# A change to a kernel

A Trainium2 kernel in raw Bass. Each change is traced through the code before it is run; then its result is given, and at the end why.

## The inputs

From the reference program:

~~~python
kernel_name = 'mk_sandwich_d1_jaxref_r4_e9ebc0'
_drawn_inputs = setup_inputs
def setup_inputs(seed: int=0):
    np.random.seed(seed)
    _w = jnp.asarray
    def _L0_attn_setup():
        import jax, jax.numpy as jnp
        import numpy as np
        B, S, HIDDEN = (2, 512, 1024)
        TP = 2
        PART = HIDDEN // TP
        NUM_HEADS = 16 // TP
        HEAD_DIM = PART // NUM_HEADS
        MASKED_BIAS = -10000.0
        key = jax.random.key(seed)
        k_x, k_wq, k_bq, k_wo, k_bo = jax.random.split(key, 5)
        x = jax.random.normal(k_x, (B, S, HIDDEN), dtype=jnp.float32)
        w_qkv = jax.random.normal(k_wq, (3 * PART, HIDDEN), dtype=jnp.float32) * 0.02
        b_qkv = jax.random.normal(k_bq, (3 * PART,), dtype=jnp.float32) * 0.02
        w_o = jax.random.normal(k_wo, (HIDDEN, PART), dtype=jnp.float32) * 0.02
        b_o = jax.random.normal(k_bo, (HIDDEN,), dtype=jnp.float32) * 0.02
        return {'x': x, 'w_qkv': w_qkv, 'b_qkv': b_qkv, 'w_o': w_o, 'b_o': b_o}
    _L0_attn_in = _L0_attn_setup()
    def _L0_ffn_setup():
        import jax, jax.numpy as jnp
        import numpy as np
        RANKS = (8, 16, 32, 64)
        TOPK = 1
        SCALING = 1.0 / 4
        key = jax.random.key(seed)
        ks = jax.random.split(key, 7)
        D_IN, D_OUT, MAX_R, N_RANKS = (1024, 1024, 64, len(RANKS))
        B_, S_ = (4, 512)
        return {'hidden_states': jax.random.normal(ks[0], (B_, S_, D_IN), jnp.float32), 'W': jax.random.normal(ks[1], (D_OUT, D_IN), jnp.float32) * 0.02, 'b': jax.random.normal(ks[2], (D_OUT,), jnp.float32) * 0.02, 'A': jax.random.normal(ks[3], (MAX_R, D_IN), jnp.float32) * 0.02, 'B': jnp.zeros((D_OUT, MAX_R), jnp.float32) + jax.random.normal(ks[4], (D_OUT, MAX_R), jnp.float32) * 0.02, 'gate_w': jax.random.normal(ks[5], (N_RANKS, D_IN), jnp.float32) * 0.02, 'gate_b': jax.random.normal(ks[6], (N_RANKS,), jnp.float32) * 0.02}
    _L0_ffn_in = _L0_ffn_setup()
    _d = {'L0_attn_x': _L0_attn_in['x'], 'L0_attn_w_qkv': _L0_attn_in['w_qkv'], 'L0_attn_b_qkv': _L0_attn_in['b_qkv'], 'L0_attn_w_o': _L0_attn_in['w_o'], 'L0_attn_b_o': _L0_attn_in['b_o'], 'L0_ffn_W': _L0_ffn_in['W'], 'L0_ffn_b': _L0_ffn_in['b'], 'L0_ffn_A': _L0_ffn_in['A'], 'L0_ffn_B': _L0_ffn_in['B'], 'L0_ffn_gate_w': _L0_ffn_in['gate_w'], 'L0_ffn_gate_b': _L0_ffn_in['gate_b']}
    _x0 = _d['L0_attn_x']
    _d['L0_attn_x'] = jax.random.normal(jax.random.fold_in(jax.random.key(seed), 1), (8, 512, 1024), dtype=_x0.dtype)
    del _x0
    return _d
def setup_inputs(seed=0):
    import zlib
    import numpy as np
    out = dict(_drawn_inputs(seed))
    spreads = {}
    factors = {'L0_ffn_b': 3.238, 'L0_ffn_gate_b': 22.242}
    for name, (base, spread) in spreads.items():
        noise = np.random.default_rng([zlib.crc32(name.encode()), seed]).standard_normal(out[name].shape)
        drawn = base * np.exp(spread * noise) if base else spread * noise
        out[name] = jnp.asarray(drawn.astype(out[name].dtype))
    for name, factor in factors.items():
        out[name] = (out[name] * factor).astype(out[name].dtype)
    return out
~~~

## The kernel

This version passes the check below. Parts that the changes do not touch are left out, as marked.

~~~python
from collections import namedtuple
from contextlib import ExitStack
import concourse.bass as bass
from concourse import mybir
ALU = mybir.AluOpType
ACT = mybir.ActivationFunctionType
AX = mybir.AxisListType
F32 = mybir.dt.float32
F32R = mybir.dt.float32r
U32 = mybir.dt.uint32
P = 128
EPS = 1e-5
MASKED = -10000.0
Programs = namedtuple("Programs", "sync gpsimd vector scalar tensor last_transposes last_values last_low", defaults=(None,) * 3)
class Constants:
    def __init__(self, nc, ctx, NG, S):
        def sb(name, shape, dt):
            return ctx.enter_context(nc.sbuf_tensor(name, shape, dt))
# ... lines 19 to 24 left out
class Output:
    AHEAD = 4
    def __init__(self, nc, ctx, whole, S, D, PART, R, NAG):
        def sb(name, shape, dt, c=ctx):
            return c.enter_context(nc.sbuf_tensor(name, shape, dt))
        def sem(name):
            return whole.enter_context(nc.semaphore(name))
# ... lines 32 to 34 left out
        with ExitStack() as early:
            wo_raw = sb("wo_raw", [P, KV, D], F32, early)
# ... lines 37 to 42 left out
        with ExitStack() as early:
            wag_raw = sb("wag_raw", [P, KD, NAG], F32, early)
            B_raw = sb("B_raw", [P, D], F32, early)
# ... lines 46 to 52 left out
        with ExitStack() as early:
            self.z = sb("z", [P, D], F32, early)
            self.xs = [sb("xt0", [P, D], F32, early)]
# ... lines 56 to 64 left out
        row = [[36 + 5 * i + j for j in range(5)] for i in range(6)]
# ... lines 66 to 102 left out
        .rearrange("b p k t -> (b p) k t")
def attention_phase(nc, whole, x, wqkvT, bqk, bv, valsT, wl_late, vals_stored, ps_o, C, W, woT, bo, wagT, BT, gb):
    NB, S, D = x.shape
    E = wqkvT.shape[1]
    PART = E // 3
    HD = 64
    NH = PART // HD
    NPAIR = NH // 2
    KD = D // P
    NT = S // P
    assert NT == 4 and NH == 8 and S == 512
    PT_OFF = [0, 512, 896, 1152]
    PT_N = 1280
    PT_GROUP = [(0, 512), (512, 512), (1024, 256)]
    PT_BLOCKS = [(i, j, PT_OFF[j] + (i - j) * P) for j in range(NT) for i in range(j, NT)]
    S_OFF = {3: 0, 2: 512, 0: 896, 1: 1024}
    PS_OFF = {3: 0, 2: 512, 1: 1024, 0: 1408}
    FLOOR = [896, 1280, 1407]
    WITH_FLOOR = {3: (0, 512), 2: (512, 897), 1: (1024, 1281), 0: (1407, 1536)}
    LOW_AT, DIAGONAL_AT, ROOM = 10, 20, 26
    WHOLE, FIRST, SECOND = range(KD), range(KD // 2), range(KD // 2, KD)
    BETWEEN = [
        ([("v", 0, 0, WHOLE), ("v", 1, 0, WHOLE)], []),
        ([("v", 2, 0, WHOLE)], [("v", 3, 0, WHOLE)]),
        ([("k", 2, 0, FIRST)], [("k", 2, 0, SECOND)]),
        ([("q", 2, 0, FIRST)], [("q", 2, 0, SECOND)]),
        ([("k", 3, 0, FIRST)], [("k", 3, 0, SECOND)]),
        ([("q", 3, 0, FIRST), ("q", 3, 0, SECOND)], [("k", 0, 1, FIRST)]),
        ([("q", 0, 1, FIRST)], [("k", 0, 1, SECOND)]),
        ([("q", 0, 1, SECOND)], [("k", 1, 1, FIRST)]),
        ([("k", 1, 1, SECOND)], [("q", 1, 1, FIRST)]),
        ([("q", 1, 1, SECOND)], []),
    ]
    BETWEEN_LAST = [
        ([("v", 0, 0, WHOLE), ("v", 1, 0, WHOLE)], []),
        ([("v", 2, 0, WHOLE)], [("v", 3, 0, WHOLE)]),
        ([("k", 2, 0, WHOLE)], [("q", 2, 0, WHOLE)]),
        ([("k", 3, 0, WHOLE)], [("q", 3, 0, FIRST)]),
        ([("q", 3, 0, SECOND)], []),
    ]
    TURNED = {2: [(0, 0), None, (0, 1)], 3: [(1, 0), (1, 1), (2, 0)], 4: [(2, 1), (3, 0), (3, 1)]}
    X_SLOT = 5
    BARE = 6
    AHEAD = (1, 2, 3, 6, 7)
    BEHIND = 4
    SLOTS = len(BETWEEN)
    KEPT = KD - 2
    with ExitStack() as ctx:
        def sb(name, shape, dt, c=ctx):
            return c.enter_context(nc.sbuf_tensor(name, shape, dt))
        def sem(name):
            return whole.enter_context(nc.semaphore(name))
        wh_v = sb("wh_v", [P, KD, PART], F32R)
        wl_v = sb("wl_v", [P, KEPT, PART], F32R)
        with ExitStack() as shared:
            x3 = sb("x3", [P, 2, PART], F32, shared)
        wl_v_late = sb("wl_v_late", [P, KD - KEPT, PART], F32R)
        with ExitStack() as early:
            xs = sb("xs", [P, 3, D], F32, early)
        xs_words = sb("xs_words", [P, 3, D], F32R)
        wh = sb("wh", [P, KD, 2 * PART], F32R)
        wl = sb("wl", [P, KD, 2 * PART], F32R)
        xTh = sb("xTh", [P, KD, S], F32R)
        xTl = sb("xTl", [P, KD, S], F32R)
        kst, qst = [], []
        for i in range(2):
            kst.append(sb(f"kst{i}", [P, 2, 2, S], F32R))
            qst.append(sb(f"qst{i}", [P, 2, S], F32R))
        RAW = 5
        with ExitStack() as early:
            raw = sb("raw", [P, RAW, 2 * PART], F32, early)
# ... lines 174 to 182 stand in the diff
        bqk_s = sb("bqk_s", [P, 2 * NPAIR], F32)
        bv_s = sb("bv_s", [HD, NH], F32)
        stats = sb("stats", [P, NT, 12], F32)
        mv = sb("mv", [P, NT, 2], F32)
        var_eps = sb("var_eps", [P, NT], F32)
        rstd = sb("rstd", [P, NT], F32)
        nmean = sb("nmean", [P, NT], F32)
        shift0 = sb("shift0", [P, 1], F32)
        mone = sb("mone", [P, 1], F32)
        hold = sb("hold", [1, 15], F32)
        nm = sb("nm", [P, 2, 4], F32)
        acc = sb("acc", [P, 2, 4], F32)
        wm = sb("wm", [P, 2, 4], F32)
        cw = sb("cw", [P, 2, 4], F32)
        nwm = sb("nwm", [P, 2, 4], F32)
        den = sb("den", [P, 2, 4], F32)
        rden = sb("rden", [P, 2, 4], F32)
        wn = sb("wn", [P, 2, 4], F32R)
        ps_s = ctx.enter_context(nc.psum_tensor("ps_s", [P, 3 * 512], F32))
        ps_j = [ps_o[:, i, :] for i in range(2)]
        ps_t = [ctx.enter_context(nc.psum_tensor(f"ps_t{i}", [P, 512], F32)) for i in range(2)]
        ps_v = ctx.enter_context(nc.psum_tensor("ps_v", [P, 512], F32))
        x_landed = [sem(f"x_landed{i}") for i in range(NT)]
        w_landed = [sem(f"w_landed{i}") for i in range(RAW)]
        bias_landed = sem("bias_landed")
        consts = sem("consts")
        w_hi = sem("w_hi")
        w0_lo = sem("w0_lo")
# ... lines 211 to 216 stand in the diff
        xn_ready = sem("xn_ready")
        t_full = [sem(f"t_full{i}") for i in range(2)]
        t_hi = sem("t_hi")
        t_lo = sem("t_lo")
        x0_full = sem("x0_full")
        x0_hi = sem("x0_hi")
        x0_lo = sem("x0_lo")
        x_full = sem("x_full")
        x_raw = sem("x_raw")
        x_read = sem("x_read")
        x_hi_act = sem("x_hi_act")
        x_hi_pool = sem("x_hi_pool")
        x_lo_dve = sem("x_lo_dve")
        x_lo_pool = sem("x_lo_pool")
        wl_back = sem("wl_back")
        k_full = sem("k_full")
        k_high = sem("k_high")
        k_low = sem("k_low")
        q_full = sem("q_full")
        q_high = sem("q_high")
        q_low = sem("q_low")
        v_full = sem("v_full")
        v_high = sem("v_high")
        v_low = sem("v_low")
        vsum_ready = sem("vsum_ready")
        vsum_high = sem("vsum_high")
        vsum_low = sem("vsum_low")
        totals_full = sem("totals_full")
        totals_high = sem("totals_high")
        totals_low = sem("totals_low")
        k_dup = [sem(f"k_dup{i}") for i in range(2)]
        s_done = sem("s_done")
        held = sem("held")
        mask_done = sem("mask_done")
        nm_ready = sem("nm_ready")
        exp_done = sem("exp_done")
        cw_done = sem("cw_done")
        den_ready = sem("den_ready")
        rden_ready = sem("rden_ready")
        d_ready = sem("d_ready")
        p_begun = sem("p_begun")
        p_ready = sem("p_ready")
        p_moved = [sem(f"p_moved{i}") for i in range(2)]
        ident_turned = sem("ident_turned")
        pv_done = sem("pv_done")
        vlo_done = sem("vlo_done")
        vals_ready = sem("vals_ready")
        next_landed = [sem(f"next_landed{n}") for n in range(len(W.chunks))]
        next_hi = W.next_hi
        next_lo, next_lo_pool = W.next_lo, W.next_lo_pool
        HIGH_ROWS = [PT[:, PT_OFF[j]:PT_OFF[j] + (NT - j) * P] for j in range(NT)]
        LOW_ROWS = [PT[:, LOW_AT * P + PT_OFF[j]:LOW_AT * P + PT_OFF[j] + (NT - j) * P] for j in range(NT)]
        HIGH_GROUPS = [PT[:, o:o + n] for o, n in PT_GROUP]
        LOW_GROUPS = [PT[:, LOW_AT * P + o:LOW_AT * P + o + n] for o, n in PT_GROUP]
        DIAGONALS = [PT[:, (DIAGONAL_AT + 3 * q) * P:(DIAGONAL_AT + 3 * q + 3) * P] for q in range(2)]
        xf = x.rearrange("b s d -> (b s) d")
        vf = valsT.rearrange("b c t -> (b c) t")
        ident, mhalf, eps, vt = C.ident, C.mhalf, C.eps, C.vt
        VSUM_HIGH, VSUM_LOW = totals[:, 0:NH // 2, :], totals[:, NH // 2:, :]
        W_CHUNKS = [[k] for k in range(KD)] + [[k, k + 1] for k in range(0, KD, 2)]
        def wh_chunk(n):
            ks = W_CHUNKS[n]
            return wh[:, ks[0], :] if len(ks) == 1 else wh_v[:, ks[0]:ks[0] + 2, :]
        def wl_chunk(n):
            ks = W_CHUNKS[n]
            if len(ks) == 1:
                return wl[:, ks[0], :]
            return wl_v[:, ks[0]:ks[0] + 2, :] if ks[0] < KEPT else wl_v_late[:, :, :]
        def wl_values(k):
            return wl_v[:, k, :] if k < KEPT else wl_v_late[:, k - KEPT, :]
        def raw_chunk(n):
            return raw[:, n % RAW, :] if n < KD else raw[:, n % RAW, :].rearrange("p (k c) -> p k c", k=2)
        def x_half(t, b, g):
            cols = slice(g * PART, (g + 1) * PART)
# ... lines 291 to 301 left out
        def x0_bank(t, g):
            if t == 1:
                return ps_v if g else ps_s[:, 1024:1536]
            return ps_t[g] if t == 2 else ps_s[:, 512 * g:512 * g + 512]
        X_BANK = {(0, 0): 1, (0, 1): 1, (1, 0): 0, (1, 1): 0, (2, 1): 1, (3, 0): 1, (3, 1): 1}
        def x_bank(t, g):
            return ps_s[:, 0:512] if (t, g) == (2, 0) else ps_j[X_BANK[t, g]]
# ... lines 309 to 312 left out
        def turned(h, place):
            half = TURNED.get(h, [None] * 3)[place]
            return [] if half is None else [half]
        def between(table, h, part, b):
            return [(kind, p, b + ahead, ks) for kind, p, ahead, ks in table[h][part]]
        def sync(sp):
# ... lines 319 to 321 left out
            def dup_k(p, b):
                sp.wait_ge(k_low, 4 * b + p + 1)
                sp.dma_start(kst[p % 2][HD:P, 0, :, :].bitcast(F32), kst[p % 2][0:HD, 0, :, :].bitcast(F32)).then_inc(k_dup[p % 2], 16)
                sp.dma_start(kst[p % 2][0:HD, 1, :, :].bitcast(F32), kst[p % 2][HD:P, 1, :, :].bitcast(F32)).then_inc(k_dup[p % 2], 16)
# ... lines 326 to 328 left out
            def move_p(h, b):
                H, q = 8 * b + h, h % 2
                sp.wait_ge(p_begun, H + 1)
                sp.dma_start(p_words[:, q, 0:S_OFF[0]].bitcast(F32), pr[:, q, 0:S_OFF[0]]).then_inc(p_moved[q], 16)
                sp.wait_ge(p_ready, H + 1)
                sp.dma_start(p_words[:, q, S_OFF[0]:].bitcast(F32), pr[:, q, S_OFF[0]:]).then_inc(p_moved[q], 16)
            def store_vals(h, b):
                sp.wait_ge(vals_ready, 1 + 8 * b + h + 1)
                sp.dma_start(vf[bass.ds(b * PART + h * HD, HD), :], vt[0:HD, :]).then_inc(vals_stored, 16)
# ... lines 338 to 437 left out
        def gpsimd(pool):
# ... lines 439 to 470 left out
            def normalise(h, b):
                q = h % 2
                pool.drain()
                for i in reversed(range(NT)):
                    at = pr[:, q, S_OFF[i]:S_OFF[i] + (i + 1) * P]
# ... lines 476 to 517 left out
            def tile_residual(n):
                pool.wait_ge(W.x_landed[0], 16 * (n + 1))
                for half in range(2):
                    pool.wait_ge(W.z_done, 2 + 2 * n + half + 1)
                    cols = slice(PART * half, PART * half + PART)
# ... lines 523 to 558 left out
            for i in range(NT):
                pool.memset(cnt[:, i:i + 1], float(S - (i + 1) * P)).then_inc(consts, 1)
            pool.memset(wm[:, :, :], 0.0).then_inc(consts, 1)
            pool.memset(ones[:, :].bitcast(F32), 1.0).then_inc(consts, 1)
# ... lines 563 to 572 left out
            for t in range(NT):
# ... lines 574 to 579 left out
        def vector(dve):
# ... lines 581 to 608 left out
            def q_lo(p, b):
                dve.wait_ge(q_high, 4 * b + p + 1)
                for s in range(2):
                    own, other = (slice(0, HD), slice(HD, P)) if s == 0 else (slice(HD, P), slice(0, HD))
                    last = dve.scalar_tensor_tensor(
                        out=qst[p % 2][other, s, :], in0=q_bank(p, b)[own, :], scalar=bqk_s[own, p:p + 1],
                        in1=qst[p % 2][own, s, :].bitcast(F32), op0=ALU.add, op1=ALU.subtract)
                last.then_inc(q_low, 1)
            def k_lo(p, b):
                dve.wait_ge(k_high, 4 * b + p + 1)
                for s in range(2):
                    own = slice(0, HD) if s == 0 else slice(HD, P)
                    last = dve.scalar_tensor_tensor(
                        out=kst[p % 2][own, s, 1, :], in0=k_bank(p, b)[own, :],
                        scalar=bqk_s[own, NPAIR + p:NPAIR + p + 1],
                        in1=kst[p % 2][own, s, 0, :].bitcast(F32), op0=ALU.add, op1=ALU.subtract)
                last.then_inc(k_low, 1)
            def v_lo(t, b):
                dve.wait_ge(v_high, 4 * b + t + 1)
                if t > 0:
                    dve.wait_ge(v_low, 4 * b + t)
                    done = dve.tensor_tensor(vt[:, :], ps_j[t % 2][:, :], vt[:, :], ALU.add)
                    if t == NT - 1:
                        done.then_inc(vsum_ready, 1)
                dve.tensor_tensor(v[:, t, :, HD:2 * HD], ps_j[t % 2][:, :].rearrange("p (h c) -> p h c", h=NH),
                                  v[:, t, :, 0:HD].bitcast(F32), ALU.subtract).then_inc(v_low, 1)
# ... lines 635 to 638 left out
            def totals_lo(b):
                dve.wait_ge(totals_high, b + 1)
                dve.tensor_tensor(totals[:, :, HD:2 * HD], ps_t[1][:, :].rearrange("p (h c) -> p h c", h=NH),
                                  totals[:, :, 0:HD].bitcast(F32), ALU.subtract).then_inc(totals_low, 1)
            def scores_mask(h, b):
# ... lines 644 to 648 left out
                diag = ps_s[:, 384:1536].rearrange("p (i c) -> p i c", c=384)[:, :, 0:P]
                dve.copy_predicated(diag, m.unsqueeze(1).to_broadcast([P, 3, P]),
                                    masked[:, :].unsqueeze(1).to_broadcast([P, 3, P])).then_inc(mask_done, 1)
                dve.copy_predicated(ps_s[:, PS_OFF[0]:PS_OFF[0] + P], m, masked[:, :].to_broadcast([P, P])).then_inc(mask_done, 1)
            def scores_most(h, b):
                H, q = 8 * b + h, h % 2
                dve.wait_ge(mask_done, len(FLOOR) + 2 * H + 2)
                for i in range(NT):
                    lo, hi = WITH_FLOOR[i]
                    last = dve.tensor_reduce(nm[:, q, i:i + 1], ps_s[:, lo:hi], AX.X, ALU.max, negate=True)
# ... lines 659 to 665 left out
            def vals_sum(h, b):
# ... lines 667 to 669 left out
                dve.scalar_tensor_tensor(out=vt[0:HD, :], in0=ps_v[0:HD, :], scalar=bv_s[:, h:h + 1],
                                         in1=vt[HD:P, :], op0=ALU.add, op1=ALU.add).then_inc(vals_ready, 1)
# ... lines 672 to 679 left out
            def tile_out(n, half, statistics=True):
                cols = slice(PART * half, PART * half + PART)
# ... lines 682 to 703 left out
            def tile_low():
                for g in range(2):
                    dve.wait_ge(W.x2_hi, g + 1)
                    dve.tensor_tensor(W.x2Tl[0][:, 4 * g:4 * g + 4, :],
                                      ps_s[:, 512 * g:512 * g + 512].rearrange("p (k t) -> p k t", k=4),
# ... lines 709 to 853 left out
                vals_sum(6, b)
                p_lo(7, 2, b)
                next_low(W.wag[4])
                next_low(W.wag[5])
                next_low(W.wag[6])
                product_statistics(2)
                vals_sum(7, b)
                tile_statistics(1)
            def split_w(n):
                dve.wait_ge(w_hi, n + 1)
                dve.tensor_tensor(wl_chunk(n), raw_chunk(n), wh_chunk(n).bitcast(F32), ALU.subtract)\
                    .then_inc(w_ready, 1)
            for t in range(3):
                layernorm_stats(t, 0)
            layernorm_stats(3, 0)
            for t in range(NT):
                x0_low(t)
            for n in range(1, KD + 2):
                split_w(n)
            dve.wait_ge(bias_landed, 32)
            dve.wait_ge(consts, 15)
            for at in FLOOR:
                dve.memset(ps_s[:, at:at + 1], MASKED).then_inc(mask_done, 1)
            k_lo(0, 0)
            q_lo(0, 0)
            for n in range(KD + 2, len(W_CHUNKS)):
                split_w(n)
            k_lo(1, 0)
            q_lo(1, 0)
            with dve.Fori(0, NB - 1) as b:
                body(b)
            last_body(NB - 1)
        def scalar(act):
            def normalise_x0():
                act.wait_ge(x0_shift, 1)
                for g in range(2):
                    act.activation(x_half(0, 0, g), x_half(0, 0, g), ACT.Identity, scale=rstd[:, 0:1], bias=shift0[:, :])\
                        .then_inc(x0_first, 1)
            def x0_high(t):
                for g in range(2):
                    act.wait_ge(x0_full, 2 * t + g + 1)
                    act.activation(x_place(xTh, t, g), x0_bank(t, g)[:, :].rearrange("p (k t) -> p k t", k=4), ACT.Copy)\
                        .then_inc(x0_hi, 1)
            def x_back(t, g, b):
                act.wait_ge(x_full, 8 * b - 7 + 2 * t + g)
                act.activation(x_half(t, b, g), x_bank(t, g)[:, :], ACT.Copy).then_inc(x_raw, 1)
            def x_high(g, b):
                if g == 0:
                    act.wait_ge(x_read, b)
                else:
                    act.wait_ge(q_full, 4 * b)
                for t in range(4 if g == 0 else 2):
                    act.wait_ge(x_raw, 8 * b - 7 + 2 * t + g)
                    act.activation(x_place(xTh, t, g), x_turned(t, b, g), ACT.Copy).then_inc(x_hi_act, 1)
            def p_hi(h, g, b):
                n = PT_GROUP[g][1] // P
                act.wait_ge(t_full[g % 2], 8 * b + h + 1 if g == 1 else 2 * (8 * b + h) + g // 2 + 1)
                act.activation(HIGH_GROUPS[g], ps_t[g % 2][:, 0:n * P].rearrange("p (n c) -> p n c", n=n), ACT.Copy)\
                    .then_inc(t_hi, 1)
            def vsum_hi(b):
                act.wait_ge(vsum_ready, b + 1)
                act.activation(VSUM_HIGH, vt[:, :].rearrange("p (h c) -> p h c", h=NH // 2), ACT.Copy)\
                    .then_inc(vsum_high, 1)
            def totals_hi(b):
                act.wait_ge(totals_full, b + 1)
                act.activation(totals[:, :, 0:HD], ps_t[1][:, :].rearrange("p (h c) -> p h c", h=NH), ACT.Copy)\
                    .then_inc(totals_high, 1)
            def q_hi(p, b):
                act.wait_ge(q_full, 4 * b + p + 1)
                for s in range(2):
                    own = slice(0, HD) if s == 0 else slice(HD, P)
# ... lines 925 to 930 stand in the diff
                    own = slice(0, HD) if s == 0 else slice(HD, P)
                    last = act.activation(kst[p % 2][own, s, 0, :], k_bank(p, b)[own, :], ACT.Identity,
                                          bias=bqk_s[own, NPAIR + p:NPAIR + p + 1])
                last.then_inc(k_high, 1)
            def v_hi(t, b):
                act.wait_ge(v_full, 4 * b + t + 1)
                if t == 0:
                    act.wait_ge(vals_stored, 16 + 16 * 8 * b)
                    act.activation(vt[:, :], ps_j[0][:, :], ACT.Copy)
                act.activation(v[:, t, :, 0:HD], ps_j[t % 2][:, :].rearrange("p (h c) -> p h c", h=NH), ACT.Copy)\
                    .then_inc(v_high, 1)
            def exps(h, b):
                H, q = 8 * b + h, h % 2
                act.wait_ge(nm_ready, H + 1)
                act.activation(wm[:, q, 0:3], nm[:, q, 0:3], ACT.Exp, bias=masked[:, :])
                for i in range(NT):
                    n = (i + 1) * P
                    last = act.activation(pr[:, q, S_OFF[i]:S_OFF[i] + n], ps_s[:, PS_OFF[i]:PS_OFF[i] + n], ACT.Exp,
                                          bias=nm[:, q, i:i + 1], accum_out=acc[:, q, i:i + 1])
                last.then_inc(exp_done, 1)
            def vals_lo_part(h, b):
                H = 8 * b + h
                act.wait_ge(pv_done, H + 3)
                act.wait_ge(vals_ready, 1 + H)
                act.activation(vt[HD:P, :], ps_v[HD:P, :], ACT.Copy).then_inc(vlo_done, 1)
            def next_high(n):
                what, _, raw_place, hi, _ = W.chunks[n]
                act.wait_ge(next_landed[n], 32 if what == "B" else 16)
                act.activation(hi, raw_place, ACT.Copy).then_inc(next_hi, 1)
            def tile_vals_high(n):
                act.wait_ge(W.v_landed[n % 2], 16 * (n // 2 + 1))
                if n >= 2:
                    act.wait_ge(W.o_full, 2 * n - 2)
                act.activation(W.vh[:, n % 2, :, :], W.vraw[:, n % 2, :, :], ACT.Copy).then_inc(W.v_hi, 1)
            def tile_norm(out_, in_, c, row, done, n=0):
                act.wait_ge(W.ln_ready[c], n + 1)
                if n > 0:
                    act.wait_ge(W.x1_done, 2 * n + 2)
                for half in range(2):
                    cols = slice(PART * half, PART * half + PART)
                    act.activation(out_[:, cols], in_[:, cols], ACT.Identity, scale=W.rstd[row], bias=W.shift[row])\
                        .then_inc(done, 1)
            def tile_high():
                for g in range(2):
                    act.wait_ge(W.x2_full, 2 + g + 1)
                    act.activation(W.x2Th[0][:, 4 * g:4 * g + 4, :],
                                   ps_s[:, 512 * g:512 * g + 512].rearrange("p (k t) -> p k t", k=4), ACT.Copy)\
                        .then_inc(W.x2_hi, 1)
            def body(b):
                n = b + 1
                exps(0, b)
                v_hi(0, b)
                v_hi(1, b)
                exps(1, b)
                v_hi(2, b)
                p_hi(0, 0, b)
                p_hi(0, 1, b)
                v_hi(3, b)
                vsum_hi(b)
                p_hi(0, 2, b)
                totals_hi(b)
                x_back(0, 0, n)
                exps(2, b)
                p_hi(1, 0, b)
                p_hi(1, 1, b)
                vals_lo_part(0, b)
                x_back(0, 1, n)
                k_hi(2, b)
                p_hi(1, 2, b)
                x_back(1, 0, n)
                p_hi(2, 0, b)
# ... lines 1002 to 1115 left out
            def split_w(n):
                act.wait_ge(w_landed[n % RAW], 16 * (n // RAW + 1))
                act.activation(wh_chunk(n), raw_chunk(n), ACT.Copy).then_inc(w_hi, 1)
            act.wait_ge(consts, 15)
            act.activation(C.ident_words[:, :], ident[:, :], ACT.Copy).then_inc(ident_turned, 1)
# ... lines 1121 to 1143 left out
        def values(pe, h, b):
# ... lines 1145 to 1149 left out
            for j in range(NT):
                for rows in (HIGH_ROWS[j], LOW_ROWS[j]):
                    pe.matmul(ps_v[:, j * P:], v[:, j, h, :], rows, start=(j == 0 and rows is HIGH_ROWS[0]), stop=False,
                              skip_group_check=True)
            if h > 0:
                value_totals_spread(pe, h, b)
        def value_totals_spread(pe, h, b):
            H = 8 * b + h
            pe.wait_ge(d_ready, H + 1)
            pe.matmul(ps_v[:, 0:3 * P], totals[:, h, :], DIAGONALS[h % 2], start=False, stop=True,
                      skip_group_check=True).then_inc(pv_done, 1)
        def value_totals(pe, b):
            pe.wait_ge(vsum_low, b + 1)
            pe.wait_ge(t_lo, 3 * 8 * b + 2)
            for part in (VSUM_HIGH, VSUM_LOW):
                last = pe.matmul(ps_t[1][:, :], ones[:, 0:1].to_broadcast([P, P]), part.rearrange("p h c -> p (h c)"),
                                 start=(part is VSUM_HIGH), stop=(part is VSUM_LOW))
            last.then_inc(totals_full, 1)
        def transpose_p(pe, h, g, b, moved=False):
# ... lines 1169 to 1181 left out
            for i, j, at in PT_BLOCKS:
                if o <= at < o + n:
# ... lines 1184 to 1186 left out
                    else:
                        last = pe.transpose(place, pr[:, h % 2, first:first + P], ident[:, :])
# ... lines 1189 to 1193 left out
        def tensor(pe):
# ... lines 1195 to 1230 left out
            def bank_free(kind, p, b, last):
                if kind == "k":
                    if p == 3 and not last:
                        pe.wait_ge(x_raw, 8 * b + 4)
                    elif p == 2:
                        pe.wait_ge(v_low, 4 * b + 3)
                    else:
                        pe.wait_ge(k_low, 4 * b + p)
                elif p == 2 and not last:
                    pe.wait_ge(x_raw, 8 * b + 2)
                elif p == 2:
                    pe.wait_ge(v_low, 4 * b + 4)
                elif p == 3 and not last:
                    pe.wait_ge(x_raw, 8 * b + 8)
                else:
                    pe.wait_ge(q_low, 4 * b + p)
            def project(kind, p, b, ks, last=False):
                ps = (k_bank if kind == "k" else q_bank)(p, b)
                first = isinstance(b, int) and b == 0 and p < 2
                if 0 in ks and not first:
                    bank_free(kind, p, b, last)
                c = (kind == "k") * PART + p * P
                if (kind, p) == ("k", 0) and not first:
                    if ks[0] in (0, 4):
                        pe.wait_ge(x_hi_act, 6 * b - (2 if ks[0] == 0 else 0))
                    if ks[0] == 4:
                        pe.wait_ge(x_hi_pool, 2 * b)
                    for w, xT in ((wh, xTh), (wl, xTh), (wh, xTl)):
                        if xT is xTl and ks[0] in (0, 4):
                            pe.wait_ge(x_lo_dve, 8 + 3 * b - (1 if ks[0] == 0 else 0))
                            pe.wait_ge(x_lo_pool, 5 * b - (3 if ks[0] == 0 else 0))
                        for k in ks:
                            done = pe.matmul(ps[:, :], w[:, k, c:c + P], xT[:, k, :],
                                             start=(k == 0 and w is wh and xT is xTh),
                                             stop=(k == KD - 1 and xT is xTl), skip_group_check=True)
                else:
                    for k in ks:
                        for w, xT in ((wh, xTh), (wh, xTl), (wl, xTh)):
                            done = pe.matmul(ps[:, :], w[:, k, c:c + P], xT[:, k, :],
                                             start=(k == 0 and w is wh and xT is xTh), stop=(k == KD - 1 and w is wl),
                                             skip_group_check=True)
                if KD - 1 in ks:
                    done.then_inc(k_full if kind == "k" else q_full, 1)
                elif KD // 2 - 1 in ks and (kind, p) == ("q", 3):
                    done.then_inc(x_read, 1)
            def chunk(k, w, xT, first=0, last=S):
                for kind, ps in (("k", ps_j[0]), ("q", ps_j[1])):
                    c = (kind == "k") * PART
                    done = pe.matmul(ps[:, first:last], w[:, k, c:c + P], xT[:, k, first:last],
                                     start=(k == first == 0 and w is wh and xT is xTh),
                                     stop=(k == KD - 1 and w is wl), skip_group_check=True)
                    if k == KD - 1 and w is wl:
                        done.then_inc(k_full if kind == "k" else q_full, 1)
            def project_v(t, b, ks):
                if 0 not in ks:
                    pass
                elif t == 0:
                    pe.wait_ge(wl_back, 16 * b + 16)
                    pe.wait_ge(k_low, 4 * b + 2)
                elif t == 1:
                    pe.wait_ge(q_low, 4 * b + 2)
                else:
                    pe.wait_ge(v_low, 4 * b + t - 1)
                for k in ks:
                    w_high = wh_v[:, k, :]
                    for xT, w in ((xTh, w_high), (xTh, wl_values(k)), (xTl, w_high)):
                        done = pe.matmul(ps_j[t % 2][:, :], xT[:, k, t * P:(t + 1) * P], w,
                                         start=(k == 0 and xT is xTh and w is w_high), stop=(k == KD - 1 and xT is xTl))
                if KD - 1 in ks:
                    done.then_inc(v_full, 1)
            def scores(h, b, behind=False):
# ... lines 1302 to 1318 stand in the diff
                    pe.wait_ge(W.v_ready, n + 1)
                    if n == 0:
                        pe.wait_ge(next_lo, W.KV - 1)
                        pe.wait_ge((k_low, q_low)[half], 4 * NB)
                    else:
                        pe.wait_ge(W.y_done, 2 * n - 1 + half)
                for k in ks:
                    if (n, half, k) == (0, 0, W.KV - 1):
                        pe.wait_ge(next_lo_pool, 1)
                    for a, w in ((W.vh, W.woh), (W.vh, W.wol), (W.vl, W.woh)):
                        done = pe.matmul(ps_j[half][:, :], a[:, n % 2, k, :], w[:, k, PART * half:PART * half + PART],
                                         start=(k == 0 and a is W.vh and w is W.woh), stop=(k == W.KV - 1 and a is W.vl))
                if ks[-1] == W.KV - 1:
                    done.then_inc(W.o_full, 1)
            def transpose_tile():
                pe.wait_ge(exp_done, 8 * NB)
                for g in range(2):
                    pe.wait_ge(W.x2n_ready, g + 1)
                    for k in range(4):
                        done = pe.transpose(ps_s[:, 512 * g + k * P:512 * g + (k + 1) * P],
                                            W.x2n[:, (4 * g + k) * P:(4 * g + k + 1) * P], ident[:, :])
                    done.then_inc(W.x2_full, 1)
            def step(kind, p, row, ks, last):
                if kind == "v":
                    project_v(p, row, ks)
                else:
                    project(kind, p, row, ks, last)
            def steps(h, part, b, last=False):
                items = between(BETWEEN_LAST if last else BETWEEN, h, part, b)
                for kind, p, row, ks in items:
                    step(kind, p, row, ks, last)
            def turns(h, place, b):
                for t, g in turned(h, place):
                    transpose_x(t, g, b + 1)
            def half_step(h, part, half, b):
                (kind, p, row, ks), = between(BETWEEN, h, part, b)
                step(kind, p, row, ks[len(ks) // 2 * half:len(ks) // 2 * (half + 1)], False)
            def body(b):
                for h in range(SLOTS):
                    if h < NH and h != BEHIND and h not in AHEAD:
                        scores(h, b)
                    if h == NH + 1:
                        half_step(h, 0, 0, b)
                        transpose_p(pe, NH - 1, 2, b, True)
                        half_step(h, 0, 1, b)
                    else:
                        steps(h, 0, b)
                    if h == BEHIND:
                        scores(h, b, True)
                    if h == 2:
                        value_totals(pe, b)
                    turns(h, 0, b)
                    if h >= 2:
                        values(pe, h - 2, b)
                    if 1 <= h <= NH and h not in (1, BARE, NH):
                        transpose_p(pe, h - 1, 0, b, True)
                        transpose_p(pe, h - 1, 1, b, True)
                    if h == 2:
                        value_totals_spread(pe, 0, b)
                    turns(h, 1, b)
                    if h == 1:
                        half_step(h, 1, 0, b)
                    else:
                        steps(h, 1, b)
                    if h in (1, BARE, NH):
                        transpose_p(pe, h - 1, 0, b, True)
                        transpose_p(pe, h - 1, 1, b, True)
                    if h == 1:
                        half_step(h, 1, 1, b)
                    turns(h, 2, b)
                    if h + 1 in AHEAD:
# ... lines 1390 to 1427 left out
            for t in range(NT - 1):
# ... lines 1429 to 1434 left out
            transpose_x0(NT - 1)
            for _ in range(8):
                pe.transpose(ps_v[:, 0:P], ident[:, :], ident[:, :])
            pe.wait_ge(x0_hi, 2 * NT)
# ... lines 1439 to 1441 left out
            pe.wait_ge(x_lo_dve, 2 * NT)
# ... lines 1443 to 1456 left out
def output_phase(nc, whole, x, valsT, vals_stored, ps_o, C, W, woT, bf, out):
    NB, S, D = x.shape
# ... lines 1459 to 1473 left out
    with ExitStack() as ctx:
        def sb(name, shape, dt, c=ctx):
            return c.enter_context(nc.sbuf_tensor(name, shape, dt))
        def sem(name):
            return whole.enter_context(nc.semaphore(name))
# ... lines 1479 to 1500 left out
        with ExitStack() as early:
            raw1 = sb("raw1", [P, 2, PART], F32, early)
            raw2 = sb("raw2", [P, 2, PART], F32, early)
# ... lines 1504 to 1610 left out
        def gpsimd(pool):
# ... lines 1612 to 1620 left out
            def first_residual(b, i):
                pool.wait_ge(x_landed[(i + 1) % 2], 16 * (2 * b + (i + 3) // 2 if i % 2 else 2 * b + i // 2))
                for half in range(2):
                    pool.wait_ge(z_done, 2 + 2 * (4 * b + i) + half + 1)
                    cols = slice(H * half, H * half + H)
# ... lines 1626 to 1641 left out
            def second_residual(b, i):
                n = 4 * b + i
                for half in range(2):
                    pool.wait_ge(zf_done, 2 + 2 * n + half + 1)
                    cols = slice(H * half, H * half + H)
# ... lines 1647 to 1894 left out
        def scalar(act):
            def scaled(out_, in_, r):
                return act.activation(out_, in_, ACT.Identity, scale=rstd[r], bias=shift[r])
            def first_norm(b, i):
                n = 4 * b + i
                act.wait_ge(ln_ready[0], n + 1)
                for half in range(2):
                    cols = slice(H * half, H * half + H)
                    scaled(y[i % 4][:, cols], y[i % 4][:, cols], row(0, i)).then_inc(z_done, 1)
            def plane_top(which):
                top = SUMS[which][0]
                act.wait_ge(plane_sum[which], 1)
                if which == 3:
                    act.wait_ge(o_full, 2 * (2 * AHEAD))
                    for c in range(2):
                        last = act.activation(top[:, c, :], spare[c][:, :], ACT.Copy)
                else:
                    last = act.activation(top, RAW[which], ACT.Copy)
                last.then_inc(plane_high, 1)
            def first_top(b, i):
# ... lines 1915 to 1919 left out
                act.activation(rooms[:, 0, :, :], PAIR_RAW[:, 0, 0, :, :], ACT.Copy).then_inc(first_high, 1)
                act.wait_ge(sums_ready, p + 1)
                act.activation(rooms[:, 1:3, :, :], as_chunks(S21, 2), ACT.Copy).then_inc(first_high, 1)
                act.activation(rooms[:, 3, :, :], as_chunks(S3)[:, 0, :, :], ACT.Copy).then_inc(first_high, 1)
            def second_top(b, i):
# ... lines 1925 to 1928 left out
                act.activation(rooms[:, 0:2, :, :], PAIR_RAW[:, :, 1, :, :], ACT.Copy)
                act.activation(rooms[:, 2, :, :], as_chunks(S4)[:, 0, :, :], ACT.Copy).then_inc(second_high, 1)
            def second_norm(b, i):
# ... lines 1932 to 1934 left out
                for half in range(2):
                    cols = slice(H * half, H * half + H)
                    scaled(x2n[:, cols], x1[i % 4][:, cols], row(1, i)).then_inc(x2n_ready, 1)
            def x2_high(b, i):
                for g in range(2):
                    act.wait_ge(x2_full, 2 + 2 * (4 * b + i) + g + 1)
                    act.activation(x2Th[i % 2][:, 4 * g:4 * g + 4, :], ps_x[:, g, :].rearrange("p (k t) -> p k t", k=4),
                                   ACT.Copy).then_inc(x2_hi, 1)
            def v_high(b, i):
                act.wait_ge(v_landed[i % 2], 16 * (2 * b + i // 2 + 1))
                act.wait_ge(o_full, 2 * (4 * b + i) - 2)
                act.activation(vh[:, i % 2, :, :], vraw[:, i % 2, :, :], ACT.Copy).then_inc(v_hi, 1)
            def u_transposed(n):
                act.wait_ge(ut_full, n + 1)
                act.activation(uT[:, :], ps_u[:, 0:P], ACT.Copy).then_inc(ut_ready, 1)
            def last_norm(n):
                act.wait_ge(ln_ready[2], n + 1)
                for half in range(2):
                    cols = slice(H * half, H * half + H)
                    scaled(f[:, cols], f[:, cols], row(2, 0)).then_inc(zf_done, 1)
            def last_centre():
                act.wait_ge(minus_mean, 1)
                for half in range(2):
                    cols = slice(H * half, H * half + H)
# ... lines 1959 to 1990 left out
        def tensor(pe, last_transposes, last_values):
            def attention_product(b, i):
                n = 4 * b + i
                pe.wait_ge(v_ready, n + 1)
                for half in range(2):
                    pe.wait_ge(y_done, 2 * n - 1 + half)
                    cols = slice(H * half, H * half + H)
                    for k in range(KV):
                        for a, w in ((vh, woh), (vh, wol), (vl, woh)):
                            last = pe.matmul(ps_o[:, half, :], a[:, i % 2, k, :], w[:, k, cols],
                                             start=(k == 0 and a is vh and w is woh), stop=(k == KV - 1 and a is vl))
                    last.then_inc(o_full, 1)
            def pair_product(room, w, bank, start, stop):
                rooms_h, rooms_l = PAIR_ROOMS
                for k in range(2):
                    for a, part in ((rooms_h, 0), (rooms_h, 1), (rooms_l, 0)):
                        last = pe.matmul(bank, a[:, room, k, :], w[part][:, k, :],
                                         start=(start and k == 0 and a is rooms_h and part == 0),
                                         stop=(stop and k == 1 and a is rooms_l), skip_group_check=True)
# ... lines 2010 to 2055 left out
            def low_rank(banks):
                for g in banks:
                    lo, hi = BANK_COLS[g]
                    for Bp in (Bh, Bl):
                        last = pe.matmul(ps_f[:, g, 0:hi - lo], uT[:, :], Bp[:, lo:hi], start=False,
                                         stop=(Bp is Bl), skip_group_check=True)
                    last.then_inc(f_full, 1)
            def first_ffn():
                xh, xl = x2Th[0], x2Tl[0]
                def add(g, k, a, w):
                    return pe.matmul(ps_f[:, g, 0:GW], a[:, k, :], w[:, k, GW * g:GW * g + GW],
                                     start=(k == 0 and a is xh and w is wagh), stop=False, skip_group_check=True)
# ... lines 2068 to 2092 left out
            def ffn(b, i, last_tiles, first_tiles):
# ... lines 2094 to 2100 left out
                for m, g in enumerate(BANK_ORDER):
                    if first and m == 0:
                        continue
                    cols = slice(GW * g, GW * g + GW)
                    if not first or m > 1:
                        pe.wait_ge(f_done, 3 * n + m + 1)
                    for k in range(KD // 2 if first and m == 1 else 0, KD):
                        for a, w in ((xh, wagh), (xh, wagl), (xl, wagh)):
                            last = pe.matmul(ps_f[:, g, 0:GW], a[:, k, :], w[:, k, cols],
                                             start=(k == 0 and a is xh and w is wagh), stop=False,
                                             skip_group_check=True)
# ... lines 2112 to 2148 left out
def build(nc, valsT, wl_late, out, x, wqkvT, bqk, bv, woT, bo, wagT, bf, gb, BT):
    with ExitStack() as whole:
        C = Constants(nc, whole, gb.shape[0], x.shape[1])
        with ExitStack() as room:
# ... lines 2153 to 2179 left out
def kernel(L0_attn_x, L0_attn_w_qkv, L0_attn_b_qkv, L0_attn_w_o, L0_attn_b_o, L0_ffn_W, L0_ffn_b, L0_ffn_A,
# ... lines 2181 to 2187 left out
    part = b_qkv.shape[0] // 3
    arrays = {
        "x": c(x),
        "wqkvT": c(np.asarray(L0_attn_w_qkv).T),
        "bqk": c(b_qkv[:2 * part].reshape(-1, P).T),
        "bv": c(b_qkv[2 * part:].reshape(-1, 64).T),
# ... lines 2194 to 2203 left out
    valsT = nc.dram_tensor("valsT", (x.shape[0], part, x.shape[1]), F32, kind="Internal").ap()
    wl_late = nc.dram_tensor("wl_late", (P, 2, part), F32, kind="Internal").ap()
# ... lines 2206 to 2209 left out
~~~

## The check

Each version is built for the chip and then run in the instruction-level simulator with its race detector on. The run must end, and the outputs must be finite and agree with the reference within bounds. A version can fail by a data race, a semaphore race, a deadlock, NaN or inf, wrong values, a read of memory that it has not written, or a refusal by the build. The simulator fills memory that was never written with NaN and refuses most reads of bytes that still belong to an earlier tile.

## Change 1, to the kernel above

~~~diff
--- before.py
+++ after.py
@@ -174,9 +174,11 @@
         v = sb("v", [P, NT, NH, 2 * HD], F32R)
         PT = sb("PT", [P, ROOM * P], F32R)
         totals = sb("totals", [P, NH, 2 * HD], F32R)
+        q_copy = sb("q_copy", [P, 2, 2 * P], F32R)
+        ones = sb("ones", [P, 2], F32R)
+        with ExitStack() as early:
+            pr = sb("pr", [P, 2, PT_N], F32, early)
         p_words = sb("p_words", [P, 2, PT_N], F32R)
-        ones = sb("ones", [P, 2], F32R)
-        pr = sb("pr", [P, 2, PT_N], F32)
         maskf = sb("maskf", [P, P], F32)
         masked = sb("masked", [P, 1], F32)
         cnt = sb("cnt", [P, 4], F32)
@@ -211,6 +213,7 @@
         w_ready = sem("w_ready")
         mv_ready = sem("mv_ready")
         ve_done = sem("ve_done")
+        q_copied = sem("q_copied")
         words_landed = [sem(f"words_landed{i}") for i in range(3)]
         x0_shift = sem("x0_shift")
         x0_first = sem("x0_first")
@@ -925,6 +928,11 @@
                     last = act.activation(qst[p % 2][own, s, :], q_bank(p, b)[own, :], ACT.Identity,
                                           bias=bqk_s[own, p:p + 1])
                 last.then_inc(q_high, 1)
+                act.wait_ge(q_high, 4 * b + p + 1)
+                for s in range(2):
+                    own, other = (slice(0, HD), slice(HD, P)) if s == 0 else (slice(HD, P), slice(0, HD))
+                    last = act.activation(q_copy[other, p % 2, :], qst[p % 2][own, s, P:3 * P].bitcast(F32), ACT.Copy)
+                last.then_inc(q_copied, 1)
             def k_hi(p, b):
                 act.wait_ge(k_full, 4 * b + p + 1)
                 for s in range(2):
@@ -1302,17 +1310,20 @@
                 H, p, s = 8 * b + h, h // 2, h % 2
                 if h % 2 == 0:
                     pe.wait_ge(q_low, 4 * b + p + 1)
+                    pe.wait_ge(q_copied, 4 * b + p + 1)
                     pe.wait_ge(k_dup[p % 2], 32 * (2 * b + p // 2 + 1))
                 if h > 0:
                     pe.wait_ge(exp_done, H)
                 if behind:
                     pe.wait_ge(x_raw, 8 * b + 5)
-                for i in range(NT):
-                    for part in range(2):
-                        last = pe.matmul(ps_s[:, PS_OFF[i]:PS_OFF[i] + (i + 1) * P],
-                                         qst[p % 2][:, s, i * P:(i + 1) * P],
-                                         kst[p % 2][:, s, part, 0:(i + 1) * P],
-                                         start=(part == 0), stop=(part == 1), skip_group_check=True)
+                own, other = (slice(0, HD), slice(HD, P)) if s == 0 else (slice(HD, P), slice(0, HD))
+                for i in (3, 2, 0, 1):
+                    pe.matmul(ps_s[:, PS_OFF[i]:PS_OFF[i] + (i + 1) * P], qst[p % 2][:, s, i * P:(i + 1) * P],
+                              kst[p % 2][:, s, 0, 0:(i + 1) * P], start=(i != 1), stop=False, skip_group_check=True)
+                for i, rows in ((3, own), (1, other), (2, other), (0, own)):
+                    q_rows = qst[p % 2][own, s, i * P:(i + 1) * P] if rows is own else q_copy[other, p % 2, (i - 1) * P:i * P]
+                    last = pe.matmul(ps_s[:, PS_OFF[i]:PS_OFF[i] + (i + 1) * P], q_rows,
+                                     kst[p % 2][rows, s, 1, 0:(i + 1) * P], start=False, stop=True, skip_group_check=True)
                 last.then_inc(s_done, 1)
             def tile_product(n, half, ks):
                 if ks[0] == 0:
~~~

### Trace

1. The diff, hunk by hunk.
 - Allocation: `q_copy` [128,2,256] F32R is new (2048 B per partition). `ones` moves up. `pr` goes into a closed `early` stack, so `p_words` (same shape, 10240 B) takes its bytes.
 - Semaphore: `q_copied` is new.
 - `q_hi`: a wait on `q_high`, two ScalarE copies from `qst` to `q_copy`, then `q_copied` +1.
 - `scores`: a wait on `q_copied`. Eight K=128 matmuls become four K=128 and four K=64, with new order and new start flags on `ps_s`.

2. Space. `q_copy` adds 2048 B and the overlay gives back 10240 B, so later tiles sit 8192 B lower. `raw` (20480 B) is still overlaid by `v` (16384 B) and the start of `PT`, since both keep their places before the change.

3. `q_copy` contents. For s=0, own is 0:64 and other 64:128. The copy reads `qst[p % 2][own, s, P:3 * P]`, 256 elements, into `q_copy[other, p % 2, :]`, also 256. For s=1 the halves swap, so each s has its own partitions. Query tiles 1 and 2 are held. The read `(i - 1) * P:i * P` gives 0:128 for i=1 and 128:256 for i=2, which are tiles 1 and 2. Starts at 0 and 64 with a shift between halves have the same form as the existing `q_lo` on VectorE. ScalarE can read and write SBUF, and the copy writes F32R.

4. Is the read after write on ScalarE covered? `last.then_inc(q_high, 1)` precedes `act.wait_ge(q_high, 4 * b + p + 1)`. For p=0, b=0 the wait is for 1; for p=3, b=1 it is for 8. `q_high` has one increment per pair, as `q_lo` also assumes. The queue is FIFO, so the s=0 half is complete too. The wait needs only earlier ScalarE work, hence no deadlock.

5. Does `scores` see the copy? Even h waits `q_copied >= 4b+p+1`; the odd head of the pair follows on the same queue. Both s halves precede the increment. VectorE's `q_lo` writes only `qst[other, s]`, while the copy reads `qst[own, s]`, so these are disjoint.

6. Reuse of `q_copy[.., p % 2, ..]`. The copy for p+2 follows `q_full` for p+2. `BETWEEN` puts that projection in slot 3 for p=2 and `BETWEEN_LAST` in slot 2, and PE order places it after `scores(0)` and `scores(1)`. The next batch's p=0 is projected in slots 6 and 7. Its readers-to-be-finished are heads 4 and 5, at slots 4 and 5. For p=1 the q steps are in slots 8 and 9, after heads 6 and 7. Matmuls complete in program order, so `q_full` covers the old reads of both `qst` and `q_copy`.

7. Arithmetic. The K=128 matmul with part 0 gives (q_high + q_low)·k_high, because `dup_k` fills both halves of `kst`. The K=64 matmul gives q_high·k_low. For `other` rows the k_low copy comes from `dup_k`, which moves both parts and is waited for by `k_dup`. Only q_low·k_low vanishes, a product of two rounding remainders. Both operands of each K=64 matmul start at the same partition: own with own, other with other.

8. Written bits. `PS_OFF`: i=3 fills bank 0 (0:512), i=2 bank 1 (512:896), i=1 bank 2 (1024:1280), i=0 bank 2 (1408:1536). High order is 3, 2, 0, 1 with `start=(i != 1)`. i=0 starts and clears all bank 2 bits, then i=1 without start overwrites clear columns and sets them. i=0's bits stay set because i=1 no longer clears. All four low matmuls therefore accumulate. Floors at 896, 1280 and 1407 lie outside every output range.

9. Row tiles in one bank. Low order: 3 own bank 0; 1 other bank 2; 2 other bank 1; 0 own bank 2. Can 1 and 0 meet in bank 2 from different row tiles? The Trainium skill on PSUM says such writes collide if simultaneous. Here 2 uses the same rows as 1, so it streams after 1, and matmuls start in program order, so 0 starts after 2. Overlapping pairs include 3 with 1 (banks 0 and 2) and 2 with 0 (banks 1 and 2). The K=128 matmuls occupy both row halves. The order avoids the collision.

10. `s_done` is on the short i=0 matmul (128 columns) while i=2 has 384. Could it fire before i=2 ends? The Trainium skill on TensorE says matmuls are monotone in start and in end and that one increment on the last is sound.

11. The overlay. `move_p` now copies `pr[:, q, 0:896]` onto the same bytes as `p_words[:, q, 0:896]`, then 896:1280. Each element is rewritten with itself. The first piece goes after `p_begun`, while `normalise` goes on in reversed order 3, 2, 1, 0: rows 3 and 2 are 0:896, rows 1 and 0 are 896:1280. So the DMA's new write does not touch what the pool still works on. The exact lines placing `p_begun` are left out. `xs` and `xs_words` already have this stack form in the passing code, though their use is not shown.

12. The new hazard: `exps(h+2)` writes `pr[:, q]`, which now holds the words that PE still transposes for head h. Before, only the DMA's read had to be over. For h=0: in ScalarE's `body`, `p_hi(0, 2, b)` stands before `exps(2, b)`. It waits `t_full[0] >= 2*H+2`, which means group 2 of head 0 has been transposed; `p_hi(0,1)` covers group 1. For h=1: `p_hi(1, 2, b)` is printed and no `exps(3)` comes before it. For h=7 the group 2 transpose stands in slot 9, and `scores(1, b+1)` comes later on PE, with `exps` behind it through `s_done`, `mask_done` and `nm_ready`. Head 6's transposes end before `values(6)` in slot 8, ahead of the next batch's scores. Heads 2 to 5 depend on left-out lines 1002 to 1115 and 1390 to 1427; nothing printed breaks the pattern.

13. Is the DMA's write itself over before `exps(h+2)`? The moved transposes are gated on `p_moved` (lines left out), and group 0 contains blocks from both pieces: (0,0) from 896:1024 and (3,0) from 0:512. Its `t_full` reaches ScalarE before `exps(2)`. The direct `pr` transposes of the last body read those bytes under their own name.

14. Weighing. No printed line gives a certain fault. The riskiest new access is `exps(h+2)` into bytes still read as `p_words`; for the printed heads `p_hi(h, 2, b)` ahead of it closes this. The remaining risk is a data race for a middle head in unprinted lines, or a strict view of row tiles in bank 2. The forecast is a pass.

Verdict before the run: it passes the check (chance of passing: 75 in 100).

### Result

The version failed with a data race.

~~~text
PsumBankConflict: PSUM bank conflict (core 0): PE WRITE(ps_s) and the earlier PE WRITE(ps_s) both use PSUM bank 4, partitions 0-31, and nothing orders them: the earlier instruction is PE instruction #146 and engine PE is only synchronized with PE instructions through #92. PSUM collision: two Tensor Engine matmuls from different row tiles (stationary operands at SBUF partitions 64 and 0, tiling mode 64x128) write the same PSUM bank quadrant (partitions 0-127 and 0-127) without ordering. The PE array runs different row tiles of one tiling mode concurrently; on trn2 this is NRT error 1004 (PSUM_COLLISION) at 4 or more fp32 columns per matmul and silently wrong sums at 1-2 columns.
Prior Instruction I-4091 :  PE Matmult out=[dt.float32@ps_s_set+1024:[[1536, 128], [1, 256]]] in=[dt.float32r@kst0_set+131584:[[2048, 64], [1, 256]], dt.float32r@q_copy_set+32768:[[512, 64], [1, 128]]] start_tensor_calc=False stop_tensor_calc=True tile_size=(64, 128) tile_position=(64, 0) 
Current Instruction I-4093 :  PE Matmult out=[dt.float32@ps_s_set+1408:[[1536, 128], [1, 128]]] in=[dt.float32r@kst0_set+512:[[2048, 64], [1, 128]], dt.float32r@qst0_set:[[1024, 64], [1, 128]]] start_tensor_calc=False stop_tensor_calc=True tile_size=(64, 128) tile_position=(0, 0)  update:S[s_done]++1
~~~

## Trying a fix

Step 9 saw this pair and dismissed it. The current instruction I-4093 writes `ps_s` at 1408, 128 columns, with its stationary at partition 0: i=0, `own`. The prior I-4091 writes 1024, 256 columns, from partition 64: i=1, `other`. Both columns lie in the third bank of `ps_s`, which the message calls bank 4. The tuple in the low loop puts i=2 between them on the rows of i=1, but program order is no completion wait: PE is synchronized only through #92, and different row tiles run concurrently. A repair must give both writers of that bank one row tile, or a wait. `qst` holds all four query tiles in `own`, while `q_copy` lacks tile 0, so moving i=1 to `own` needs no more data. No other printed matmul takes half the rows.

~~~diff
--- before.py
+++ after.py
@@ -1321,5 +1321,5 @@
                     pe.matmul(ps_s[:, PS_OFF[i]:PS_OFF[i] + (i + 1) * P], qst[p % 2][:, s, i * P:(i + 1) * P],
                               kst[p % 2][:, s, 0, 0:(i + 1) * P], start=(i != 1), stop=False, skip_group_check=True)
-                for i, rows in ((3, own), (1, other), (2, other), (0, own)):
+                for i, rows in ((3, own), (2, other), (1, own), (0, own)):
                     q_rows = qst[p % 2][own, s, i * P:(i + 1) * P] if rows is own else q_copy[other, p % 2, (i - 1) * P:i * P]
                     last = pe.matmul(ps_s[:, PS_OFF[i]:PS_OFF[i] + (i + 1) * P], q_rows,
~~~

Each bank of `ps_s` now gets its low products from one row tile: 3 `own`, 2 `other`, then 1 and 0 `own`. The next head swaps halves, but `exp_done` orders it behind `s_done`; head 0 likely has its own wait. The order of sums per column is unchanged, and tile 1 of `q_copy` merely goes unread. The remaining risk is the overlay of `pr` and `p_words`, which the early failure may have hidden in left-out lines. Chance of passing: 75 in 100.

The patched version passed the check.

The run confirms that one row tile per bank of `ps_s` passes, and that the check finds nothing else; the patched version was not run on a chip. It cures the fault without a wait. It gives up running i=1 on the other row half. Tile 1 of `q_copy` is now copied unread: `P:3 * P` could shrink to tile 2. "A repair must" is too narrow: full-height matmuls would also do. Head 0's wait is a guess: the printed `scores` has no `exp_done` wait for it.

## Why change 1 failed

By the Trainium skill's PSUM page, different row tiles may not write one bank at the same time, and software must synchronise them; disjoint columns do not help. Before the change every scores matmul used all 128 rows, so no two row tiles existed and queue order was enough.

On a chip the collision class is real. Whether this pair overlaps despite the i=2 matmul between is not run.

The trace in hindsight. Step 9 went wrong. It found the pair and closed it with "matmuls start in program order, so 0 starts after 2". Start order was taken as proof that the writes of i=1 are over. When i=2 starts, i=1 may still be draining, and i=0 on the other rows need not wait for it. The rule that step 9 itself cites asks for synchronisation between row tiles, and the printed loop has no wait between the two, which was enough to see it.

Step 14 then ranked this as a "strict view of row tiles in bank 2" behind the overlay of `pr` and `p_words`, and said that no printed line gives a certain fault. The loop gives an unordered pair that the check refuses. The patched version keeps the overlay unchanged and passes, so that concern was not the failure. The counts in steps 2, 3 and 8 stand.

To carry over. When full-height matmuls are split into K=64 ones, list for each PSUM bank the start partitions of the operands of all K=64 matmuls that write it between two waits or drains; two different row tiles of one tiling mode in one bank and quadrant need a real wait or an explicit drain, or can be moved to one row tile, to full height or to separate banks. A K=64 matmul in between is no substitute.
